# A change to a kernel

A Trainium2 kernel in Tile. Each change is traced through the code before it is run; then its result is given, and at the end why.

## The inputs

The reference program's inputs, by name, type and shape:

~~~text
x: float32 [4, 512, 512]
ctx_2048: float32 [4, 64, 512]
itok_Sx4_0_63: int32 [512, 4]
g_xattn: float32 [2]
g_ffn: float32 [2]
L0_xattn_desc_router: float32 [64, 512]
L0_xattn_W_q: float32 [512, 512]
L0_xattn_b_q: float32 [512]
L0_ffn_gate_w: float32 [32, 512]
L0_ffn_bias: float32 [32]
L0_ffn_w_gate: float32 [32, 256, 512]
L0_ffn_w_up: float32 [32, 256, 512]
L0_ffn_w_down: float32 [32, 512, 256]
L0_ffn_sg: float32 [256, 512]
L0_ffn_su: float32 [256, 512]
L0_ffn_sd: float32 [512, 256]
L1_ffn_router_w: float32 [8, 512]
L1_ffn_gate_w: float32 [8, 512, 352]
L1_ffn_up_w: float32 [8, 512, 352]
L1_ffn_down_w: float32 [8, 352, 512]
L1_ffn_s_gate_w: float32 [512, 704]
L1_ffn_s_gate_b: float32 [704]
L1_ffn_s_up_w: float32 [512, 704]
L1_ffn_s_up_b: float32 [704]
L1_ffn_s_down_w: float32 [704, 512]
L1_ffn_s_down_b: float32 [512]
~~~

## The kernel

This version passes the check below. Parts that the changes do not touch are left out, as marked.

~~~python
import math
from contextlib import ExitStack
import concourse.bass as bass
import concourse.tile as tile
from concourse import mybir
from concourse._compat import with_exitstack
from concourse.masks import make_identity
F32 = mybir.dt.float32
I32 = mybir.dt.int32
AF = mybir.ActivationFunctionType
ALU = mybir.AluOpType
AX = mybir.AxisListType
PSUM = bass.MemoryType.PSUM
DRAM = bass.MemoryType.DRAM
P = 128
B, S, D = 4, 512, 512
T = B * S
NT = T // P
TB = S // P
DC = D // P
N = 64
KSET = 4
HEADS = 16
HD = D // HEADS
# ... lines 25 to 27 left out
HC = CAP - P
NT2 = 3 * E0 // 2
NSLOT = E0 * CAP
E1, I1 = 8, 352
NT4 = (2 * T + E1 * (P - 1)) // P
NTS = 2 * T // P + E1 // 2
NCOL4 = E1 * T // P
NROW = 9
NYK = 7
NW = 3
WROW = 2 * DC * I1
GROUPS = [[TB * b + g for b in range(B)] for g in range(TB)]
EARLY = 2
PLACE = {t: (g, j) for g, ts in enumerate(GROUPS) for j, t in enumerate(ts)}
EPS = 1e-5
BIG = 3.0e38
SENT = -3.3e38
HIT = 3.3e38
EXP = [1.000000032258689, 0.4999999419164143, 0.16666430800008777, 0.041668004726484326,
       0.008374195651311374, 0.0013843606757282282]
ATANH = [2.0000000079251326, 0.6666631453227477, 0.4002491838338203, 0.2796046659571802,
# ... lines 49 to 58 left out
):
    nc = tc.nc
    V, A, G, PE = nc.vector, nc.scalar, nc.gpsimd, nc.tensor
    const = ctx.enter_context(tc.tile_pool(name="const", bufs=1))
    dram = ctx.enter_context(tc.tile_pool(name="dram", bufs=1, space=DRAM))
    sm = ctx.enter_context(tc.tile_pool(name="sm", bufs=2))
    work = ctx.enter_context(tc.tile_pool(name="work", bufs=2))
    ps_t = ctx.enter_context(tc.tile_pool(name="ps_t", bufs=2, space=PSUM))
    ps = ctx.enter_context(tc.tile_pool(name="ps", bufs=2, space=PSUM))
    h_dram = dram.tile([T, D + E0], F32, name="h_dram")
    y_dram = dram.tile([NSLOT + P, D], F32, name="y_dram")
    cnt_dram = dram.tile([(NT + 1) * E0, P], F32, name="cnt_dram")
    h4_dram = dram.tile([T, D], F32, name="h4_dram")
    slot_dram = dram.tile([E1 * T, 2], F32, name="slot_dram")
    y4_dram = dram.tile([2 * T, D], F32, name="y4_dram")
    xs = [const.tile([P, D], F32, name=f"x{t}") for t in range(NT)]
    lnT = [const.tile([P, DC, S], F32, name=f"lnT{g}") for g in range(B)]
    descT_sb = const.tile([P, DC, N], F32, name="descT_sb")
    nc.sync.dma_start(out=descT_sb, in_=descT)
    wq_sb = []
    for ec in range(DC):
        wq = work.tile([P, D], F32, name=f"wq{ec}", tag="row", bufs=NROW)
        nc.sync.dma_start(out=wq, in_=w_q[ec * P : (ec + 1) * P, :])
        wq_sb.append(wq)
    itok_sb = const.tile([P, TB, KSET], I32, name="itok_sb")
    nc.sync.dma_start(out=itok_sb, in_=itok.rearrange("(s p) k -> p s k", p=P))
    bq_sb = const.tile([P, DC], F32, name="bq_sb")
    nc.sync.dma_start(out=bq_sb, in_=b_q)
    gx = const.tile([P, 2], F32, name="gx")
    nc.sync.dma_start(out=gx, in_=g_xattn.partition_broadcast(P))
    gf = const.tile([P, 2], F32, name="gf")
    nc.sync.dma_start(out=gf, in_=g_ffn.partition_broadcast(P))
    ctx_sb = const.tile([P, B // 2, D], F32, name="ctx_sb")
    gate0_sb = const.tile([P, DC, E0], F32, name="gate0_sb")
    bias0_sb = const.tile([P, E0], F32, name="bias0_sb")
    gate1_sb = const.tile([P, DC, E1], F32, name="gate1_sb")
# ... lines 95 to 108 left out
    ident = const.tile([P, P], F32, name="ident")
    make_identity(nc, ident)
    ones = const.tile([P, P], F32, name="ones")
    V.memset(ones, 1.0)
    tri = const.tile([P, P], F32, name="tri")
# ... lines 114 to 117 left out
    inv_n = const.tile([P, P], F32, name="inv_n")
    V.memset(inv_n, 1.0 / N)
    tokid = const.tile([P, NT], I32, name="tokid")
    G.iota(tokid, pattern=[[P, NT]], base=0, channel_multiplier=1)
    tok1 = const.tile([P, NT], F32, name="tok1")
    G.tensor_scalar(tok1, tokid, 1.0, None, ALU.add)
    scope12 = ExitStack()
    sm12 = scope12.enter_context(tc.tile_pool(name="sm12", bufs=1))
    tri1 = sm12.tile([P, P], F32, name="tri1")
    G.tensor_tensor(tri1, tri, ident, ALU.add)
    ident2 = sm12.tile([P, N], F32, name="ident2")
    G.tensor_tensor(ident2, ident[:, :N], ident[:, N:], ALU.add)
    iota_i = sm12.tile([P, N], I32, name="iota_i")
    G.iota(iota_i, pattern=[[1, N]], base=0, channel_multiplier=0)
    iota_f = sm12.tile([P, N], F32, name="iota_f")
    G.tensor_copy(iota_f, iota_i)
    NQ = NT2 // 3
    slot_no = const.tile([P, NQ, 3], F32, name="slot_no")
# ... lines 136 to 140 left out
    odd = const.tile([P, NQ, 3], F32, name="odd")
# ... lines 142 to 144 left out
    expert_i = sm12.tile([P, NQ, 3], I32, name="expert_i")
    G.iota(expert_i, pattern=[[2, NQ], [0, 3]], base=0, channel_multiplier=0)
    expert = const.tile([P, NQ, 3], F32, name="expert")
    G.tensor_copy(expert, expert_i)
    G.tensor_tensor(expert, expert, odd, ALU.add)
    neg4e = const.tile([P, NQ, 3], F32, name="neg4e")
    G.tensor_scalar(neg4e, expert, -float(P // E0), None, ALU.mult)
    zrow_i = sm12.tile([P, NQ, 2], I32, name="zrow_i")
    G.iota(zrow_i, pattern=[[-3 * P, NQ], [-2 * P, 2]], base=NSLOT, channel_multiplier=1)
    zrow = sm12.tile([P, NQ, 2], F32, name="zrow")
    G.tensor_copy(zrow, zrow_i)
    back = sm12.tile([P, NQ, 2], F32, name="back")
    G.memset(back, 0.0)
    G.memset(back[:, :, 1], float(CAP))
    wbuf = [const.tile([P, WROW + 3 * D], F32, name=f"wbuf{w}") for w in range(NW)]
    def rsqrt_near(y, w, a):
        q = w[1]
        V.tensor_scalar(y.bitcast(I32), a.bitcast(I32), -0.5, 1597463007.0, ALU.mult, ALU.add)
        V.tensor_tensor(w[0], y, y, ALU.mult)
        V.tensor_tensor(w[0], w[0], a, ALU.mult)
        V.tensor_scalar(q, w[0], 0.375, -1.25, ALU.mult, ALU.add)
        V.tensor_tensor(q, q, w[0], ALU.mult)
        V.scalar_tensor_tensor(y, q, 1.875, y, ALU.add, ALU.mult)
    def rsqrt(a, n, tag):
        y = sm.tile([P, n], F32, name=f"rs_{tag}", tag=f"rs_{n}")
        w = sm.tile([P, 2, n], F32, name=f"rw_{tag}", tag=f"rw_{n}")
        rsqrt_near(y, (w[:, 0], w[:, 1]), a)
        w = w[:, 0]
        V.tensor_tensor(w, y, y, ALU.mult)
        V.scalar_tensor_tensor(w, w, -0.5, a, ALU.mult, ALU.mult)
        V.scalar_tensor_tensor(y, w, 1.5, y, ALU.add, ALU.mult)
        return y
    def exp_parts(e, c, m, q):
        magic = 12582912.0
        V.tensor_scalar(c, c, -87.0, None, ALU.max)
        V.tensor_scalar(m, c, 1.4426950408889634, magic, ALU.mult, ALU.add)
        V.tensor_scalar(m, m, magic, None, ALU.subtract)
        V.scalar_tensor_tensor(c, m, -0.693359375, c, ALU.mult, ALU.add)
        V.scalar_tensor_tensor(c, m, 2.12194440e-4, c, ALU.mult, ALU.add)
        V.tensor_scalar(q, c, EXP[-1], None, ALU.mult)
        for a in EXP[-2::-1]:
            V.scalar_tensor_tensor(q, q, a, c, ALU.add, ALU.mult)
        V.tensor_scalar(c.bitcast(I32), m, 127.0, 8388608.0, ALU.add, ALU.mult)
        V.scalar_tensor_tensor(e, q, 1.0, c, ALU.add, ALU.mult)
    def exp_neg(e, a, n, tag):
        m = sm.tile([P, n], F32, name=f"em_{tag}", tag=f"em_{tag}")
        q = sm.tile([P, n], F32, name=f"eq_{tag}", tag=f"eq_{tag}")
        exp_parts(e, a, m, q)
    def transposed(dst, src, name, part=slice(0, P)):
        pt = ps_t.tile([P, DC, P], F32, name=name, tag="pt")
        for c in range(DC):
            PE.transpose(pt[:, c, :], src[:, c * P : (c + 1) * P], ident)
        A.copy(dst, pt[:, :, part])
    def top_picks(s, k, width, v8, rep, mr):
        n = s.shape[1]
        for j in range(n):
            V.max(out=v8[:, j, :], in_=s[:, j, :width])
        V.tensor_copy(rep[:, :, :k], v8[:, :, :k])
        for j in range(n):
            V.match_replace(
                out=mr[:, j, :], in_to_replace=rep[:, j, :], in_values=s[:, j, :], imm_value=HIT
            )
    before = ExitStack()
    ENG = mybir.EngineType
    before.enter_context(tc.manual_schedule(engines={ENG.PE, ENG.DVE, ENG.Activation}))
    inv_sqrt_d = 1.0 / math.sqrt(D)
    NP = 2 * TB
    def tiles2(p):
        return [GROUPS[2 * p + a][k] for k in range(B) for a in range(2)]
    zero = work.tile([P, D], F32, name="zero", tag="row", bufs=NROW)
    G.memset(zero, 0.0)
    full = sm12.tile([E0, P], F32, name="full")
# ... lines 217 to 220 left out
    chain = sm12.tile([P, 7, NP * E0], F32, name="chain")
    flat = chain.rearrange("p a n -> p (a n)")
    itok_f = sm12.tile([P, TB, KSET], F32, name="itok_f")
    V.tensor_copy(itok_f, itok_sb)
    mask, bm = chain[:, 0, :].rearrange("p (g n) -> p g n", n=N), sm12.tile([P, TB, N], F32, name="bm")
# ... lines 226 to 232 left out
    pm = ps.tile([P, D], F32, name="pm", tag="g")
# ... lines 234 to 239 left out
    pb = ps.tile([1, N], F32, name="pb", tag="u")
# ... lines 241 to 244 left out
    msum = sm12.tile([P, 1], F32, name="msum")
    mrow = work.tile([P, D], F32, name="mrow", tag="sg")
# ... lines 247 to 249 left out
    bq_desc = sm12.tile([1, N], F32, name="bq_desc")
    V.tensor_copy(bq_desc, pb)
    pmt = ps.tile([P, DC + 1, N], F32, name="pmt", tag="u")
# ... lines 253 to 255 left out
    mT = sm12.tile([P, DC, N], F32, name="mT")
# ... lines 257 to 261 left out
    s1 = sm12.tile([P, NP, N + 6], F32, name="s1")
    G.memset(s1[:, :, N:], SENT)
    v1, rep1 = [sm12.tile([P, NP, 8], F32, name=n) for n in ("v1", "rep1")]
    G.memset(rep1, SENT)
    PARTS = [[0], [1], [2, 3]]
    stats1, scores1, wa1, gates1 = {}, {}, {}, {}
    def tiles1(u):
        return [t for g in PARTS[u] for t in GROUPS[g]]
    def look1(u):
        n = len(tiles1(u))
        s6 = sm12.tile([P, n, 6], F32, name=f"s61_{u}", tag="s61")
        mv = stats1[u] = sm12.tile([P, n, 2], F32, name=f"mv1_{u}", tag=f"mv1_{u}")
        for j, t in enumerate(tiles1(u)):
            V.bn_stats(s6[:, j, :], xs[t])
            V.bn_aggr(mv[:, j, :], s6[:, j, :])
    def score1(p):
        pss = ps.tile([P, S], F32, name=f"pss{p}", tag="g")
# ... lines 279 to 284 left out
        sT = work.tile([P, S], F32, name=f"sT{p}", tag="sg")
        A.copy(sT, pss)
        scores1[p] = ps_t.tile([P, B, 2 * N], F32, name=f"pst{p}", tag="pt")
        for k in range(B):
            PE.transpose(scores1[p][:, k, :], sT[:, k * P : (k + 1) * P], ident)
    def pick1(u):
        na = len(PARTS[u])
        n = B * na
        a = sm12.tile([P, 5, n], F32, name=f"a1_{u}", tag="a1", bufs=2)
# ... lines 294 to 314 left out
        wa = wa1[u] = sm12.tile([P, n, N], F32, name=f"wa{u}", tag=f"wa{n}")
# ... lines 316 to 319 left out
    norms2 = [sm12.tile([P, 5, NP], F32, name=f"n2_{p}") for p in range(2)]
    def mix1(u):
# ... lines 322 to 324 left out
        pw = ps_t.tile([P, na, 2, P], F32, name=f"pw{u}", tag="pt")
# ... lines 326 to 329 left out
        wT = work.tile([P, 2, 2, P], F32, name=f"wT{u}", tag="xnT", bufs=3)
        A.copy(wT[:, :na], pw)
        def sums(kk, a):
            for r in range(2):
                k = 2 * kk + r
                j, i = B * a + k, 2 * k + off + a
                t = tiles1(u)[j]
                po = ps.tile([P, D], F32, name=f"po1_{t}", tag="ou"[(kk * na + a) % 2])
                h = slice(r * N, (r + 1) * N)
                PE.matmul(po, lhsT=wT[h, a, kk, :], rhs=ctx_sb[h, kk, :], start=True, stop=True)
                V.scalar_tensor_tensor(
                    xs[t], po, gates1[u][:, j : j + 1], xs[t], ALU.mult, ALU.add, accum_out=a5[:, 4, i : i + 1]
                )
        def means(c):
            V.tensor_scalar(a5[:, 0, c], a5[:, 4, c], -1.0 / D, None, ALU.mult)
        def squares(i):
            t = tiles2(p)[i]
            sq = work.tile([P, S], F32, name=f"sq{t}", tag="sg")
            A.activation(sq, xs[t], AF.Square, bias=a5[:, 0, i : i + 1], accum_out=a5[:, 1, i : i + 1])
# ... lines 349 to 357 left out
    def cols(t):
        g, j = PLACE[t]
        return lnT[g][:, :, j * P : (j + 1) * P]
    def norm2(p):
        nm, ss, va, nb, _ = [norms2[p][:, j, :] for j in range(5)]
        V.tensor_scalar(va, ss, 1.0 / D, EPS, ALU.mult, ALU.add)
        rs = rsqrt(va, NP, f"b{p}")
        V.tensor_tensor(nb, nm, rs, ALU.mult)
        norms2[p] = rs, nb
    def turn2(p):
        rs, nb = norms2[p]
        for j, t in enumerate(tiles2(p)):
            h = work.tile([P, D], F32, name=f"h{t}", tag="row", bufs=NROW)
            V.tensor_scalar(h, xs[t], rs[:, j : j + 1], nb[:, j : j + 1], ALU.mult, ALU.add)
            nc.sync.dma_start(out=h_dram[t * P : (t + 1) * P, :D], in_=h)
            transposed(cols(t), h, f"pth{t}")
    lgs = {}
    def logits2(p):
        pl = ps.tile([P, S], F32, name=f"pl{p}", tag="u")
# ... lines 377 to 382 left out
        lT = work.tile([P, S], F32, name=f"lT{p}", tag="sg")
        A.copy(lT[: 2 * E0, :], pl[: 2 * E0, :])
        plt = ps_t.tile([P, B, 2 * E0], F32, name=f"plt{p}", tag="pt")
        for k in range(B):
            PE.transpose(plt[:, k, :], lT[: 2 * E0, k * P : (k + 1) * P], ident[: 2 * E0, : 2 * E0])
        lgs[p] = sm12.tile([P, NP * E0], F32, name=f"lg{p}", tag="lg", bufs=2)
        A.copy(lgs[p], plt.rearrange("p k e -> p (k e)"))
    s2 = sm12.tile([P, NP, E0 + 2], F32, name="s2")
    G.memset(s2[:, :, E0:], SENT)
    v2, rep2 = [sm12.tile([P, NP, 8], F32, name=n) for n in ("v2", "rep2")]
    G.memset(rep2, SENT)
    sel2 = sm12.tile([P, B, TB, E0], F32, name="sel2")
    rows2 = sm12.tile([P, B, TB, E0], F32, name="rows2")
    G.memset(rows2[:, :, 0, :], 0.0)
    def gate2(p):
        lg, (w, u, z, c, m, q, _) = lgs[p], [chain[:, j, :] for j in range(7)]
# ... lines 399 to 433 left out
        r = sm12.tile([P, NP], F32, name=f"r2_{p}", tag="r2")
# ... lines 435 to 437 left out
        wts = sm12.tile([P, B, 2, E0], F32, name=f"wts{p}", tag="wts")
# ... lines 439 to 444 left out
    def load_w0(w, wgu_d, wd_d):
        wgu = wbuf[w % NW][:, : 2 * DC * I0].rearrange("p (c i) -> p c i", c=DC)
        wd = wbuf[w % NW][:, 2 * DC * I0 :][:, : I0 // P * D].rearrange("p (c d) -> p c d", d=D)
        nc.sync.dma_start(out=wgu, in_=wgu_d)
        nc.sync.dma_start(out=wd, in_=wd_d)
        return wgu, wd
    lim = const.tile([P, 2], F32, name="lim")
# ... lines 452 to 455 left out
    def shared0(g, wgu, wd, early):
        it = work.tile([P, I0 // P, S], F32, name=f"it0s_{g}", tag="it")
        for ic in range(I0 // P):
            pg = ps.tile([P, S], F32, name=f"pg0s_{g}_{ic}", tag="g")
            pu = ps.tile([P, S], F32, name=f"pu0s_{g}_{ic}", tag="u")
# ... lines 461 to 466 left out
            sg = work.tile([P, 512], F32, name=f"sg0s_{g}_{ic}", tag="sg")
            A.activation(sg, pg, AF.Silu)
            if early:
                A.mul(it[:, ic, :], pu, gf[:, 0:1])
                G.tensor_tensor(it[:, ic, :], it[:, ic, :], sg, ALU.mult)
                G.tensor_scalar(it[:, ic, :], it[:, ic, :], lim[:, 0:1], lim[:, 1:2], ALU.min, ALU.max)
            else:
                V.scalar_tensor_tensor(it[:, ic, :], sg, gf[:, 0:1], pu, ALU.mult, ALU.mult)
                V.tensor_scalar(it[:, ic, :], it[:, ic, :], lim[:, 0:1], lim[:, 1:2], ALU.min, ALU.max)
            yield
        for j, t in enumerate(GROUPS[g]):
            po = ps.tile([P, D], F32, name=f"po0s_{t}", tag="o")
            if early:
                PE.matmul(po, lhsT=ident, rhs=xs[t], start=True, stop=False)
            for ic in range(I0 // P):
                PE.matmul(
                    po, lhsT=it[:, ic, j * P : (j + 1) * P], rhs=wd[:, ic, :],
                    start=(ic == 0 and not early), stop=(ic == I0 // P - 1),
                )
# ... lines 486 to 489 left out
            yield
    def run(steps):
        for _ in steps:
            pass
    ws0 = load_w0(0, wsgu0, wsd0)
    mix = [mix1(u) for u in range(len(PARTS))]
    score1(0)
    look1(0)
    run(pick1(0))
    look1(1)
    next(mix[0])
    next(mix[0])
    score1(1)
    run(pick1(1))
    look1(2)
    next(mix[1])
# ... lines 506 to 509 left out
    turn2(0)
    run(pick)
    logits2(0)
    for _ in range(2):
# ... lines 514 to 521 left out
    turn2(1)
    run(route0)
    logits2(1)
    run(early0)
    next(early1)
    next(early1)
    for _ in range(4):
        next(route1)
    upto = sm12.tile([P, B + 1, E0], F32, name="upto")
    G.memset(upto[:, 0, :], 0.0)
    row_sum = sm12.tile([P, B, E0], F32, name="row_sum")
# ... lines 533 to 536 left out
    ptot = ps.tile([P, NT, E0], F32, name="ptot", tag="g")
    prior = rows2.rearrange("p k j e -> p (k j) e")
    PE.matmul(ptot[:, : NT - 1, :], lhsT=ones, rhs=prior[:, 1:, :], start=True, stop=True)
    PE.matmul(ptot[:, NT - 1, :], lhsT=ones, rhs=upto[:, B, :], start=True, stop=True)
    run(route1)
    pcnt = ps.tile([P, B, P], F32, name="pcnt", tag="u")
    for k in range(B):
        PE.matmul(pcnt[:, k, :], lhsT=sel2[:, k, :, :], rhs=tri1, start=True, stop=False)
        PE.matmul(pcnt[:, k, :], lhsT=rows2[:, k, :, :], rhs=ones, start=False, stop=True)
    counts = work.tile([P, B, P], F32, name="counts", tag="row", bufs=NROW)
    A.copy(counts, pcnt)
    nc.sync.dma_start(out=cnt_dram[: NT * E0, :].rearrange("(k p) t -> p k t", p=P), in_=counts)
    ppos = ps.tile([P, NT, E0], F32, name="ppos", tag="o")
# ... lines 550 to 552 left out
    in_tile = sm12.tile([P, 2, E0], F32, name="in_tile")
# ... lines 554 to 556 left out
    lookf = sm12.tile([P, NQ, 3], F32, name="lookf")
# ... lines 558 to 561 left out
    look2 = const.tile([P, NT2], I32, name="look2")
    V.tensor_copy(look2, lookf.rearrange("p q r -> p (q r)"))
    tok2 = const.tile([P, NT2], F32, name="tok2")
# ... lines 565 to 569 left out
    get2 = const.tile([P, NT2], I32, name="get2")
    rows_of = const.tile([P, NT, 8], I32, name="rows_of")
# ... lines 572 to 583 left out
    V.tensor_tensor(key2, key2, kept2, ALU.mult)
    run(early1)
    before.close()
    by_hand = ExitStack()
# ... lines 588 to 590 left out
    def views4(w):
        wgu = wbuf[w % NW][:, :WROW].rearrange("p (a c i) -> p a c i", a=2, c=DC)
        return wgu, wbuf[w % NW][:, WROW:].rearrange("p (c d) -> p c d", d=D)
    chunks = [(0, P), (P, P), (2 * P, I1 - 2 * P)]
    def load_shared4(u, w):
        wgu, wd = views4(w)
        nc.sync.dma_start(out=wgu[:, 0], in_=wsg1[u])
        nc.sync.dma_start(out=wgu[:, 1], in_=wsu1[u])
        wd_d = wsd1[u]
        nc.sync.dma_start(out=wd[:, 0:2, :], in_=wd_d[0 : 2 * P, :].rearrange("(c p) d -> p c d", p=P))
        nc.sync.dma_start(out=wd[: I1 - 2 * P, 2, :], in_=wd_d[2 * P :, :])
        if u == 0:
            nc.sync.dma_start(out=wd[I1 - 2 * P : I1 - 2 * P + 1, 2, :], in_=sdb1[None, :])
    W4 = 2 + E0
    W5 = W4 + 1 + NTS
    weights, rows0, xbTs, sgs, its = {}, {}, {}, {}, {}
    def parts0(i):
        q, r = divmod(i, 3)
        if r == 1:
            return [(slice(0, HC), 2 * q), (slice(HC, P), 2 * q + 1)]
        return [(slice(0, P), 2 * q + r // 2)]
    def weights0(i):
        for _, e in parts0(i):
            if e not in weights:
                weights[e] = load_w0(1 + e, wgu0[e], wd0[e])
    FIND = [range(0, 2), range(2, 4)] + [range(i, i + 4) for i in range(4, NT2, 4)]
    found = {}
    def find0(k):
        found[k] = work.tile([P, 4, P], F32, name=f"found{k}", tag="xn")
        for j, i in enumerate(FIND[k]):
            G.indirect_dma_start(
                out=found[k][:, j, :],
                out_offset=None,
                in_=cnt_dram[:, :],
                in_offset=bass.IndirectOffsetOnAxis(ap=look2[:, i : i + 1], axis=0),
                bounds_check=(NT + 1) * E0 - 1,
                oob_is_err=False,
            )
            yield
    def count0(k):
        c, n, f = slice(FIND[k][0], FIND[k][-1] + 1), len(FIND[k]), found.pop(k)
        V.tensor_tensor(f[:, :n], f[:, :n], slots2[:, c, None].to_broadcast([P, n, P]), ALU.is_le)
        tok = tok2[:, c]
        ct = sm.tile([P, 4], F32, name=f"ct{k}", tag="ct")
        V.tensor_reduce(ct[:, :n], f[:, :n], AX.X, ALU.add)
        V.tensor_tensor(tok, tok, ct[:, :n], ALU.add)
        V.tensor_scalar(get2[:, c], tok, float(T - 1), None, ALU.min)
    def get0(i):
        rows0[i] = work.tile([P, D + E0], F32, name=f"xb{i}", tag="row", bufs=NROW)
        G.indirect_dma_start(
            out=rows0[i],
            out_offset=None,
            in_=h_dram[:, :],
            in_offset=bass.IndirectOffsetOnAxis(ap=get2[:, i : i + 1], axis=0),
            bounds_check=T - 1,
            oob_is_err=False,
        )
    def in0(i):
        xbTs[i] = work.tile([P, DC, P], F32, name=f"xbT{i}", tag="xnT", bufs=3)
        transposed(xbTs[i], rows0[i], f"ptb{i}")
    def up0(i):
        xbT, xb = xbTs.pop(i), rows0.pop(i)
        gu = ps.tile([P, 2 * I0], F32, name=f"gu{i}", tag="g")
# ... lines 654 to 659 left out
        sg = work.tile([P, 512], F32, name=f"sgb{i}", tag="sg")
# ... lines 661 to 666 left out
    def turn0(i):
        pt = ps.tile([P, I0 // P, P], F32, name=f"ptj{i}", tag="u")
        sg = sgs.pop(i)
        for ic in range(I0 // P):
            PE.transpose(pt[:, ic, :], sg[:, ic * P : (ic + 1) * P], ident)
        its[i] = work.tile([P, I0 // P, P], F32, name=f"itb{i}", tag="it")
        A.copy(its[i], pt)
    def down0(i):
        it = its.pop(i)
        po = ps.tile([P, D], F32, name=f"pob{i}", tag="o")
        for ic in range(I0 // P):
            for p_, e in parts0(i):
                PE.matmul(
                    po[p_, :], lhsT=it[:, ic, p_], rhs=weights[e][1][:, ic, :],
                    start=(ic == 0), stop=(ic == I0 // P - 1),
                )
        y = work.tile([P, D], F32, name=f"y{i}", tag="row", bufs=NROW)
        V.tensor_copy(y, po)
        return y
    def mean3(b):
        pmn = ps.tile([P, D], F32, name=f"pmn{b}", tag="o")
        h = slice(b % 2 * N, (b % 2 + 1) * N)
        PE.matmul(pmn, lhsT=inv_n[h, :], rhs=ctx_sb[h, b // 2, :], start=True, stop=True)
        for t in range(b * TB, (b + 1) * TB):
            n = N if t % TB == TB - 1 else P
            V.scalar_tensor_tensor(xs[t][:n, :], pmn[:n, :], gx[:n, 1:2], xs[t][:n, :], ALU.mult, ALU.add)
    for i in range(3):
        weights0(i)
    for k in range(2):
        run(find0(k))
    count0(0)
    get0(0)
# ... lines 699 to 701 left out
    get0(3)
    run(find0(2))
    k2 = sm12.tile([P, NT, 8], F32, name="k2")
    for t in range(NT):
# ... lines 706 to 735 left out
    c4 = ctx.enter_context(tc.tile_pool(name="c4", bufs=1))
    sm4 = ctx.enter_context(tc.tile_pool(name="sm4", bufs=2))
    TURN = [0, 1, 3, 2]
    T2 = 2 * TB
    s4, mr4 = [[c4.tile([P, T2, E1 + 6], F32, name=f"{n}_{i}") for i in range(2)] for n in ("s4", "mr4")]
    v84, rep4 = [[c4.tile([P, T2, 8], F32, name=f"{n}_{i}") for i in range(2)] for n in ("v84", "rep4")]
    sel4 = [c4.tile([P, T2, E1], F32, name=f"sel4_{i}") for i in range(2)]
# ... lines 743 to 745 left out
    prior4 = c4.tile([P, NT + 1, E1], F32, name="prior4")
    G.memset(prior4[:, 0, :], 0.0)
    base_i = c4.tile([P, E1], I32, name="base_i")
    G.iota(base_i, pattern=[[-T, E1]], base=E1 * T, channel_multiplier=0)
    base4 = c4.tile([P, E1], F32, name="base4")
    G.tensor_copy(base4, base_i)
    ent = c4.tile([P, NT, 2, 2], F32, name="ent")
    ent_i = c4.tile([P, NT, 2], I32, name="ent_i")
# ... lines 754 to 761 left out
    cmask = c4.tile([P, N], F32, name="cmask")
# ... lines 763 to 767 left out
    tile_i = c4.tile([P, NT4], I32, name="tile_i")
    G.iota(tile_i, pattern=[[1, NT4]], base=0, channel_multiplier=0)
    stats4 = [sm4.tile([P, TB, 2], F32, name=f"mv4_{g}", tag=f"mv4_{g}", bufs=1) for g in range(B)]
    def look4(t):
        g, j = PLACE[t]
        s6 = sm4.tile([P, 6], F32, name=f"s64_{t}", tag="s64")
        V.bn_stats(s6, xs[t])
        V.bn_aggr(stats4[g][:, j, :], s6)
    def sums4():
        todo = [(t, k) for g in TURN for t in GROUPS[g] for k in range(K0)]
        coming = {}
        def gather1(n):
            t, k = todo[n]
            coming[n] = c4.tile([P, D], F32, name=f"yk{t}_{k}", tag="yk", bufs=NYK)
            G.indirect_dma_start(
                out=coming[n],
                out_offset=None,
                in_=y_dram[:, :],
                in_offset=bass.IndirectOffsetOnAxis(ap=rows_of[:, t, k : k + 1], axis=0),
                bounds_check=NSLOT + P - 1,
                oob_is_err=False,
            )
# ... lines 790 to 799 left out
    def scales4(g, js, tag):
        mv, n = stats4[g][:, js], len(range(TB)[js])
        a = sm4.tile([P, 2, TB], F32, name=f"va4_{tag}", tag="va4", bufs=3)
        V.tensor_scalar(a[:, 0, :n], mv[:, :, 1], EPS, None, ALU.add)
        rs = rsqrt(a[:, 0, :n], n, f"ln4_{tag}")
        V.scalar_tensor_tensor(a[:, 1, :n], mv[:, :, 0], -1.0, rs, ALU.mult, ALU.mult)
        return rs, a[:, 1, :n]
    rows4n = {}
    def norm4(g):
        rs, nb = scales4(g, slice(0, TB), f"d{g}")
        for j, t in enumerate(GROUPS[g]):
            rows4n[t] = work.tile([P, D], F32, name=f"xn4_{t}", tag="row", bufs=NROW)
            A.activation(rows4n[t], xs[t], AF.Identity, bias=nb[:, j : j + 1], scale=rs[:, j : j + 1])
            A.dma_start(out=h4_dram[t * P : (t + 1) * P, :], in_=rows4n[t])
    def turn_in4(g):
        for t in GROUPS[g]:
            transposed(cols(t), rows4n.pop(t), f"pt4_{t}")
    def logits4(g):
        pl = ps.tile([P, TB, E1], F32, name=f"pl4_{g}", tag="u")
# ... lines 819 to 839 left out
    def places4(i):
        pos = ps.tile([P, T2, E1], F32, name=f"pos4_{i}", tag="u")
        PE.matmul(pos, lhsT=tri, rhs=sel4[i], start=True, stop=False)
        PE.matmul(pos, lhsT=ones, rhs=prior4[:, i * T2 : (i + 1) * T2, :], start=False, stop=True)
        return pos
    def route4(i, pos):
        s, v8, sel = s4[i], v84[i], sel4[i]
        key = sm4.tile([P, T2, E1], F32, name=f"key4_{i}", tag="key4", bufs=1)
# ... lines 848 to 851 left out
        k8 = sm4.tile([P, T2, 8], F32, name=f"k84_{i}", tag="k84", bufs=1)
        for j in range(T2):
            V.max(out=k8[:, j, :], in_=key[:, j, :])
        slot = sm4.tile([P, T2, 2], I32, name=f"slot4_{i}", tag="slot4")
        V.tensor_scalar(slot, k8[:, :, 0:2], -1.0, float(E1 * T), ALU.mult, ALU.add)
        p = sm4.tile([P, T2, E1], F32, name=f"p4_{i}", tag="p4", bufs=1)
        a = sm4.tile([P, T2, E1], F32, name=f"a4_{i}", tag="a4", bufs=1)
# ... lines 859 to 861 left out
        r = sm4.tile([P, T2], F32, name=f"r4_{i}", tag="r4")
# ... lines 863 to 866 left out
        tiles = [(g, j) for g in TURN[2 * i : 2 * i + 2] for j in range(TB)]
# ... lines 868 to 885 left out
    gb_sb = c4.tile([P, 2, 3], F32, name="gb_sb")
    ub_sb = c4.tile([P, 2, 3], F32, name="ub_sb")
    nc.sync.dma_start(out=gb_sb, in_=sgb1)
    nc.sync.dma_start(out=ub_sb, in_=sub1)
    def keys3(b):
        kb = c4.tile([P, DC, 4, N], F32, name=f"kb{b}", tag="kb", bufs=2)
        vb = c4.tile([P, HEADS // 2, 2, HD], F32, name=f"vb{b}", tag="vb", bufs=2)
        nc.sync.dma_start(out=kb, in_=kblk[b])
        nc.sync.dma_start(out=vb, in_=vblk[b])
        return kb, vb
# ... lines 896 to 898 left out
    cneg = c4.tile([P, N], F32, name="cneg")
    V.tensor_scalar(cneg, cmask, 1.0, 10000.0, ALU.subtract, ALU.mult)
    inv_sqrt_hd = 1.0 / math.sqrt(HD)
    def stage3(pair):
# ... lines 903 to 907 left out
        for j, t in enumerate(last):
            q = work.tile([P, D], F32, name=f"q{t}", tag="xn")
# ... lines 910 to 912 left out
        qT2 = work.tile([P, 2, DC, N], F32, name=f"qT{pair}", tag="xnT", bufs=3)
# ... lines 914 to 917 left out
        at = lnT[B - 1][:, 0:2, :].rearrange("p c (h k) -> p (c h) k", k=N)
        aT = lnT[B - 1][:, 2:4, :].rearrange("p c (r m) -> p (c r) m", m=P)
        pqs = []
        for half in range(2):
            pq = ps.tile([P, 8, N], F32, name=f"pq{pair}_{half}", tag="g")
# ... lines 923 to 937 left out
        mx = sm.tile([P, HEADS], F32, name=f"mx{pair}", tag="mx")
# ... lines 939 to 946 left out
        for half in range(2):
            pt = ps_t.tile([P, 4, P], F32, name=f"pta{pair}_{half}", tag="pt")
# ... lines 949 to 953 left out
        for j, b in enumerate(bs):
            pa = ps.tile([P, D], F32, name=f"pa{b}", tag="o")
# ... lines 956 to 965 left out
    def shared4(u, w, g):
        wgu, wd = views4(w)
        it = work.tile([P, 3, S], F32, name=f"it1_{u}_{g}", tag="it")
        extra = 1 if u == 0 else 0
        if extra:
            V.memset(it[I1 - 2 * P : I1 - 2 * P + 1, 2, :], 1.0)
        for ic, (i0, ni) in enumerate(chunks):
            pg = ps.tile([P, S], F32, name=f"pg1_{u}_{g}_{ic}", tag="g")
            pu = ps.tile([P, S], F32, name=f"pu1_{u}_{g}_{ic}", tag="u")
            for a, p_ in enumerate((pg, pu)):
                for c in range(DC):
                    PE.matmul(
                        p_[:ni, :], lhsT=wgu[:, a, c, i0 : i0 + ni], rhs=lnT[g][:, c, :],
                        start=(c == 0), stop=(c == DC - 1),
                    )
            yield
            sg = work.tile([P, S], F32, name=f"sg1_{u}_{g}_{ic}", tag="sg")
            A.activation(sg[:ni, :], pg[:ni, :], AF.Silu, bias=gb_sb[:ni, u, ic : ic + 1])
            V.scalar_tensor_tensor(
                it[:ni, ic, :], pu[:ni, :], ub_sb[:ni, u, ic : ic + 1], sg[:ni, :], ALU.add, ALU.mult
            )
            yield
        for j, t in enumerate(GROUPS[g]):
            po = ps.tile([P, D], F32, name=f"po1_{u}_{t}", tag="o")
            for ic, (_, ni) in enumerate(chunks):
                k = ni + (extra if ic == 2 else 0)
                PE.matmul(
                    po, lhsT=it[:k, ic, j * P : (j + 1) * P], rhs=wd[:k, ic, :],
                    start=(ic == 0), stop=(ic == 2),
                )
            V.scalar_tensor_tensor(xs[t], po, gf[:, 1:2], xs[t], ALU.mult, ALU.add)
            if u == 1:
                nc.sync.dma_start(out=out[t * P : (t + 1) * P, :], in_=xs[t])
            yield
    queue = ExitStack()
    queue.enter_context(tc.manual_schedule(engines={ENG.Pool}))
    d0, d1, d2, d3 = dense = [shared4(0, W4, g) for g in range(B)]
    att0, att1 = [stage3(pair) for pair in range(2)]
    late2, late3 = [shared0(g, *ws0, False) for g in (2, 3)]
    sums = sums4()
    def step(gen, n=1):
        for _ in range(n):
            next(gen)
    def more(n):
        step(sums, n)
    for late, ahead in ((late2, (3, 1, 1, 1, 1, 0)), (late3, (6, 2, 1, 1, 1, 2))):
        for n in ahead:
            step(late)
            more(n)
        if late is late2:
            more(8)
    norm4(0)
    turn_in4(0)
    more(7)
    step(d0)
    more(7)
    step(d0, 2)
    more(4)
    step(d0, 2)
    more(6)
    step(d0)
    more(4)
    step(d0)
    norm4(1)
    for n in (1, 1, 2):
        step(d0)
        more(n)
    take = logits4(0)
    turn_in4(1)
    step(d1)
    more(3)
    take()
    more(7)
    step(att0)
    step(d1, 2)
    more(5)
    step(att0)
    step(d1, 2)
    more(5)
    step(att0)
    step(d1)
    more(1)
    step(att0)
    step(d1, 2)
    step(att0)
    step(d1, 2)
    step(att0)
    more(3)
    step(att1)
    step(att0)
    take = logits4(1)
    step(att1)
    take()
    step(att1)
    more(2)
    pos = places4(0)
    step(att1)
    more(3)
    step(att1, 2)
    scatter0 = route4(0, pos)
    step(att1)
    for t in GROUPS[3]:
        look4(t)
    norm4(3)
    turn_in4(3)
    take = logits4(3)
    step(d3)
    more(7)
    take()
    step(d3, 2)
    more(7)
    step(d3, 2)
    for _ in sums:
        pass
    scatter0()
    step(d3)
    norm4(2)
    step(d3, 4)
    turn_in4(2)
    take = logits4(2)
    step(d2)
    take()
    pos = places4(1)
    step(d2, 2)
    route4(1, pos)()
    queue.close()
    total4 = ps.tile([P, E1], F32, name="total4", tag="u")
    PE.matmul(total4, lhsT=ones, rhs=prior4[:, NT, :], start=True, stop=True)
    plan = c4.tile([P, 2, E1], F32, name="plan")
    magic = 12582912.0
    ntl, first = plan[:, 0, :], plan[:, 1, :]
    V.tensor_scalar(ntl, total4, 1.0 / P, 0.5 - 1.0 / (2 * P), ALU.mult, ALU.add)
    V.tensor_scalar(ntl, ntl, magic, magic, ALU.add, ALU.subtract)
    V.memset(first, 0.0)
    for e in range(1, E1):
        V.tensor_tensor(first[:, e : e + 1], first[:, e - 1 : e], ntl[:, e - 1 : e], ALU.add)
    eid = c4.tile([P, NT4], F32, name="eid")
    same = c4.tile([P, NT4], F32, name="same")
    tile_f = c4.tile([P, NT4], F32, name="tile_f")
    tile_c = c4.tile([P, NT4], F32, name="tile_c")
    V.tensor_copy(tile_f, tile_i)
    V.tensor_copy(tile_c, tile_i)
    part_f = c4.tile([P, 1], F32, name="part_f")
    V.tensor_copy(part_f, tokid[:, 0:1])
    V.tensor_scalar(eid, tile_f, first[:, 1:2], None, ALU.is_ge)
    for e in range(2, E1):
        V.scalar_tensor_tensor(eid, tile_f, first[:, e : e + 1], eid, ALU.is_ge, ALU.add)
    used_f = c4.tile([P, 1], F32, name="used_f")
    V.tensor_tensor(used_f, first[:, E1 - 1 :], ntl[:, E1 - 1 :], ALU.add)
    used = c4.tile([P, 1], I32, name="used")
    V.tensor_copy(used, used_f)
    V.memset(same, 0.0)
    V.tensor_tensor(same[:, NW:NTS], eid[:, NW:NTS], eid[:, : NTS - NW], ALU.is_equal)
    V.tensor_scalar(eid, eid, float(P), part_f, ALU.mult, ALU.add)
    V.tensor_scalar(ntl, ntl, -1.0, float(T // P), ALU.mult, ALU.add)
    column, more = tile_f, c4.tile([P, NT4], F32, name="more")
    for e in range(1, E1):
        V.tensor_scalar(more, tile_c, first[:, e : e + 1], ntl[:, e - 1 : e], ALU.is_ge, ALU.mult)
        V.tensor_tensor(column, column, more, ALU.add)
    pick4 = c4.tile([P, NT4], F32, name="pick4")
    V.tensor_scalar(pick4, column, part_f, None, ALU.is_equal)
    step(d2)
    step(d2, 5)
    tab4 = c4.tile([P, P, 2], F32, name="tab4")
    nc.sync.dma_start(out=tab4, in_=slot_dram.rearrange("(c p) k -> c p k", p=P))
    pslot = ps.tile([P, 2, NT4], F32, name="pslot", tag="u")
    for k in range(2):
        PE.matmul(pslot[:, k, :], lhsT=tab4[:, :, k], rhs=pick4, start=True, stop=True)
    slots = c4.tile([P, 2, NT4], F32, name="slots")
    V.tensor_copy(slots, pslot)
    gat4 = c4.tile([P, NT4], I32, name="gat4")
    put4 = c4.tile([P, NT4], I32, name="put4")
    gatf, putf = column, pick4
    V.tensor_scalar(gatf, slots[:, 0, :], 1.0, 1.0, ALU.max, ALU.subtract)
    V.tensor_scalar(putf, gatf, float(T), -float(T), ALU.is_ge, ALU.mult)
    V.tensor_tensor(gat4, gatf, putf, ALU.add)
    V.tensor_scalar(putf, slots[:, 0, :], 0.0, float(4 * T), ALU.is_equal, ALU.mult)
    V.scalar_tensor_tensor(put4, slots[:, 0, :], -1.0, putf, ALU.add, ALU.add)
    wrow = c4.tile([P, NT4], I32, name="wrow")
    V.scalar_tensor_tensor(wrow, same, float(4 * E1 * P), eid, ALU.mult, ALU.add)
    run(d2)
    def gather(out_, src, idx, n):
        G.indirect_dma_start(
            out=out_,
            out_offset=None,
            in_=src[:, :],
            in_offset=bass.IndirectOffsetOnAxis(ap=idx, axis=0),
            bounds_check=n - 1,
            oob_is_err=False,
        )
    xrs, xrTs, sgs, its = {}, {}, {}, {}
    at4 = [W4 + 1 + i if i < NTS else W5 + 1 + (i - NTS) % 2 for i in range(NT4)]
    def weights4(i):
        wgu, wd = views4(at4[i])
        gather(wgu.rearrange("p a c i -> p (a c i)"), wgu1, wrow[:, i : i + 1], E1 * P)
        gather(wd.rearrange("p c d -> p (c d)"), wd1, wrow[:, i : i + 1], E1 * P)
    def rows4(i):
        xrs[i] = work.tile([P, D], F32, name=f"xr{i}", tag="row", bufs=NROW)
        gather(xrs[i], h4_dram, gat4[:, i : i + 1], T)
    def in4(i):
        xrTs[i] = work.tile([P, DC, P], F32, name=f"xrT{i}", tag="xnT", bufs=3)
        transposed(xrTs[i], xrs.pop(i), f"ptr{i}")
    def up4(i):
        (wgu, _), xbT = views4(at4[i]), xrTs.pop(i)
        pg = ps.tile([P, I1], F32, name=f"pgr{i}", tag="g")
        pu = ps.tile([P, I1], F32, name=f"pur{i}", tag="u")
        for a, p_ in enumerate((pg, pu)):
            for c in range(DC):
                PE.matmul(p_, lhsT=xbT[:, c, :], rhs=wgu[:, a, c, :], start=(c == 0), stop=(c == DC - 1))
        sg = work.tile([P, 512], F32, name=f"sgr{i}", tag="sg")
        A.activation(sg[:, :I1], pg, AF.Silu)
        V.scalar_tensor_tensor(sg[:, :I1], pu, slots[:, 1, i : i + 1], sg[:, :I1], ALU.mult, ALU.mult)
        sgs[i] = sg
    def turn4(i):
        pt = ps_t.tile([P, 3, P], F32, name=f"pti{i}", tag="pt")
        it = work.tile([P, 3, P], F32, name=f"itr{i}", tag="it")
        sg = sgs.pop(i)
        for ic, (i0, ni) in enumerate(chunks):
            PE.transpose(pt[:ni, ic, :], sg[:, i0 : i0 + ni], ident)
        A.copy(it[:, 0:2, :], pt[:, 0:2, :])
        A.copy(it[: I1 - 2 * P, 2, :], pt[: I1 - 2 * P, 2, :])
        its[i] = it
    def down4(i):
        (_, wd), it = views4(at4[i]), its.pop(i)
        po = ps.tile([P, D], F32, name=f"por{i}", tag="o")
        for ic, (i0, ni) in enumerate(chunks):
            PE.matmul(po, lhsT=it[:ni, ic, :], rhs=wd[:ni, ic, :], start=(ic == 0), stop=(ic == 2))
        yr = work.tile([P, D], F32, name=f"yr{i}", tag="row", bufs=NROW)
        V.tensor_copy(yr, po)
        d = G.indirect_dma_start(
            out=y4_dram[:, :],
            out_offset=bass.IndirectOffsetOnAxis(ap=put4[:, i : i + 1], axis=0),
            in_=yr,
            in_offset=None,
            bounds_check=2 * T - 1,
            oob_is_err=False,
        )
        tc.declare_no_dep(d.ins, group="y4", reason="rows are distinct")
        tc.add_to_no_dep_group("y4", d.ins)
    for i in range(4):
        rows4(i)
    for i in range(NW - 1):
        weights4(i)
    in4(0)
    up4(0)
    weights4(NW - 1)
    in4(1)
    turn4(0)
    for i in range(NTS):
        if i + 1 < NTS:
            up4(i + 1)
        if i + 2 < NTS:
            in4(i + 2)
        if i + 4 < NTS:
            rows4(i + 4)
        down4(i)
        if i + NW < NTS:
            weights4(i + NW)
        elif i + NW == NTS:
            load_shared4(1, W5)
        if i + 1 < NTS:
            turn4(i + 1)
    by_hand.close()
    with tc.If(nc.values_load(used[0:1, :], min_val=0, max_val=NT4) > NTS):
        for i in range(NTS, NT4):
            weights4(i)
            rows4(i)
            in4(i)
            up4(i)
            turn4(i)
            down4(i)
    for t in [t for ts in GROUPS for t in ts]:
        for k in range(2):
            yr = work.tile([P, D], F32, name=f"y4_{t}_{k}", tag="row", bufs=NROW)
            nc.sync.dma_start(out=yr, in_=y4_dram[k * T + t * P : k * T + (t + 1) * P, :])
            V.tensor_tensor(xs[t], xs[t], yr, ALU.add)
    for g in range(B):
        for _ in shared4(1, W5, g):
            pass
def _host_layout(i):
    import numpy as np
    def k_major(w):
        w = np.asarray(w)
        *lead, k, m = w.shape
        w = w.reshape(*lead, k // P, P, m)
        return np.ascontiguousarray(np.moveaxis(w, -3, -2))
    def t(w):
        return np.swapaxes(np.asarray(w), -1, -2)
    def halves(w):
        w = np.asarray(w)
        return np.moveaxis(w.reshape(w.shape[0], 2, I1), 1, 0)
    def beside(g, u):
        return np.concatenate([t(g), t(u)], axis=-1)
    def by_chunk(v):
        v = np.pad(np.asarray(v).reshape(2, I1), ((0, 0), (0, 3 * P - I1)))
        return np.ascontiguousarray(v.reshape(2, 3, P).transpose(2, 0, 1))
    c = np.ascontiguousarray
    ctxs = np.asarray(i["ctx_2048"])
    kblk = np.zeros((B, 4, HD, DC, 4, N), ctxs.dtype)
    vblk = np.zeros((B, 2, N, HEADS // 2, 2, HD), ctxs.dtype)
    for j in range(4):
        kblk[:, j, :, :, j] = ctxs.reshape(B, N, DC, 4, HD)[:, :, :, j].transpose(0, 3, 2, 1)
    for j in range(2):
        vblk[:, j, :, :, j] = ctxs.reshape(B, N, HEADS // 2, 2, HD)[:, :, :, j]
    kblk = kblk.reshape(B, P, DC, 4, N)
    vblk = vblk.reshape(B, P, HEADS // 2, 2, HD)
    return {
        "x": c(np.asarray(i["x"]).reshape(T, D)),
        "xT": c(np.asarray(i["x"]).reshape(B, TB, P, DC, P).transpose(1, 4, 3, 0, 2).reshape(B, P, DC, S)),
        "ctx": c(ctxs),
        "kblk": c(kblk),
        "vblk": c(vblk),
        "itok": c(np.asarray(i["itok_Sx4_0_63"])),
        "g_xattn": c(np.asarray(i["g_xattn"])),
        "g_ffn": c(np.asarray(i["g_ffn"])),
        "descT": k_major(t(i["L0_xattn_desc_router"])),
        "w_q": c(np.asarray(i["L0_xattn_W_q"])),
        "b_q": c(np.asarray(i["L0_xattn_b_q"]).reshape(DC, P).T),
        "gate0T": k_major(t(i["L0_ffn_gate_w"])),
        "bias0": c(np.asarray(i["L0_ffn_bias"])),
        "wgu0": k_major(beside(i["L0_ffn_w_gate"], i["L0_ffn_w_up"])),
        "wd0": k_major(t(i["L0_ffn_w_down"])),
        "wsgu0": k_major(beside(i["L0_ffn_sg"], i["L0_ffn_su"])),
        "wsd0": k_major(t(i["L0_ffn_sd"])),
        "gate1T": k_major(t(i["L1_ffn_router_w"])),
        "wgu1": c(
            np.stack([k_major(i["L1_ffn_gate_w"]), k_major(i["L1_ffn_up_w"])], axis=2).reshape(E1 * P, WROW)
        ),
        "wd1": k_major(
            np.pad(np.asarray(i["L1_ffn_down_w"]), ((0, 0), (0, 3 * P - I1), (0, 0)))
        ).reshape(E1 * P, 3 * D),
        "wsg1": k_major(halves(i["L1_ffn_s_gate_w"])),
        "wsu1": k_major(halves(i["L1_ffn_s_up_w"])),
        "wsd1": c(np.asarray(i["L1_ffn_s_down_w"]).reshape(2, I1, D)),
        "sgb1": by_chunk(i["L1_ffn_s_gate_b"]),
        "sub1": by_chunk(i["L1_ffn_s_up_b"]),
        "sdb1": c(np.asarray(i["L1_ffn_s_down_b"])),
    }
def kernel(**inputs):
    import concourse.bacc as _bacc
    from concourse.bass_utils import run_bass_kernel_spmd as _run
    nc = _bacc.Bacc("TRN2", target_bir_lowering=False, num_devices=1)
    arrays, args = {}, []
    for name, a in _host_layout(inputs).items():
        arrays[f"in_{name}_dram"] = a
        args.append(
            nc.dram_tensor(f"in_{name}_dram", a.shape, mybir.dt.from_np(a.dtype), kind="ExternalInput").ap()
        )
    args.append(nc.dram_tensor("out_0_dram", (T, D), F32, kind="ExternalOutput").ap())
    with tile.TileContext(nc) as tc:
        flamingo_gated(tc, *args)
    r = _run(nc, [arrays], core_ids=[0])
    return r.results[0]["out_0_dram"].reshape(B, S, D)
~~~

## The check

Each version is built for the chip and then run in the instruction-level simulator with its race detector on. The run must end, and the outputs must be finite and agree with the reference within bounds. A version can fail by a data race, a semaphore race, a deadlock, NaN or inf, wrong values, a read of memory that it has not written, or a refusal by the build. The simulator fills memory that was never written with NaN and refuses most reads of bytes that still belong to an earlier tile. Tile gives a tile its slot at its first write; tiles of one tag take their slots in the order in which the code first writes them, while other ready work may be reordered; a deadlock over slots is found when the kernel is built.

## Change 1, to the kernel above

~~~diff
--- before.py
+++ after.py
@@ -1176,9 +1176,9 @@
         A.activation(sg[:, :I1], pg, AF.Silu)
         V.scalar_tensor_tensor(sg[:, :I1], pu, slots[:, 1, i : i + 1], sg[:, :I1], ALU.mult, ALU.mult)
         sgs[i] = sg
-    def turn4(i):
+    def turn4(i, tag="it"):
         pt = ps_t.tile([P, 3, P], F32, name=f"pti{i}", tag="pt")
-        it = work.tile([P, 3, P], F32, name=f"itr{i}", tag="it")
+        it = work.tile([P, 3, P], F32, name=f"itr{i}", tag=tag)
         sg = sgs.pop(i)
         for ic, (i0, ni) in enumerate(chunks):
             PE.transpose(pt[:ni, ic, :], sg[:, i0 : i0 + ni], ident)
@@ -1202,6 +1202,7 @@
         )
         tc.declare_no_dep(d.ins, group="y4", reason="rows are distinct")
         tc.add_to_no_dep_group("y4", d.ins)
+    after = [shared4(1, W5, g) for g in range(B)]
     for i in range(4):
         rows4(i)
     for i in range(NW - 1):
@@ -1218,6 +1219,8 @@
             in4(i + 2)
         if i + 4 < NTS:
             rows4(i + 4)
+        if i + 1 == NTS:
+            step(after[0])
         down4(i)
         if i + NW < NTS:
             weights4(i + NW)
@@ -1225,6 +1228,7 @@
             load_shared4(1, W5)
         if i + 1 < NTS:
             turn4(i + 1)
+    step(after[0], 3)
     by_hand.close()
     with tc.If(nc.values_load(used[0:1, :], min_val=0, max_val=NT4) > NTS):
         for i in range(NTS, NT4):
@@ -1232,16 +1236,15 @@
             rows4(i)
             in4(i)
             up4(i)
-            turn4(i)
+            turn4(i, "xn")
             down4(i)
     for t in [t for ts in GROUPS for t in ts]:
         for k in range(2):
             yr = work.tile([P, D], F32, name=f"y4_{t}_{k}", tag="row", bufs=NROW)
             nc.sync.dma_start(out=yr, in_=y4_dram[k * T + t * P : k * T + (t + 1) * P, :])
             V.tensor_tensor(xs[t], xs[t], yr, ALU.add)
-    for g in range(B):
-        for _ in shared4(1, W5, g):
-            pass
+    for steps in after:
+        run(steps)
 def _host_layout(i):
     import numpy as np
     def k_major(w):
~~~

### Trace

1. The hunks, in order.
- `turn4(i, tag="it")`: the SBUF tile `itr{i}`, [128, 3, 128] F32, takes its pool tag from an argument.
- `after = [shared4(1, W5, g) ...]`: four generators are made earlier than the loop that used to make them.
- In the loop, at `i + 1 == NTS`, `step(after[0])` runs before `down4(i)`. It touches PSUM tags "g" and "u", `wbuf` and `lnT[0]`.
- After the loop, `step(after[0], 3)` runs before `by_hand.close()`. It touches tags "sg", "it", "g" and "u".
- In the `tc.If`, `turn4(i, "xn")` moves the tile to tag "xn".
- The closing loop becomes `run(steps)` over `after`.

2. Constants. T = 2048, so NTS = 2*2048/128 + 4 = 36 and NT4 = (4096 + 8*127)//128 = 5112//128 = 39. The main loop runs i = 0..35, the If body i = 36, 37, 38. NW = 3 and W5 = W4 + 37.

3. Does creating the generators early read anything early? `shared4` contains `yield`, so its body, `views4(w)` included, runs only at the first `next`. `step` is still the function `def step(gen, n=1)`; the later rebinding in the printed lines is of `more`, by `column, more = tile_f, ...`, and `step` calls only `next`. The loop variable `steps` is another name. `run` iterates a part-used generator from where it stopped, so no work is lost or doubled.

4. What four steps cover. For u = 1, `extra` is 0, so no memset. Step 1 is the 8 matmuls of ic = 0 into `pg`, `pu`. Step 2 is Silu into `sg` and the VectorE write of `it[:, 0, :]`. Step 3 is the matmuls of ic = 1, and step 4 their Silu and `it[:, 1, :]`. Left for after the If are ic = 2 (96 columns), the down matmuls and the `xs` update. At the If no PSUM tile and no `sg` of this generator is pending a read; only `it` stays live.

5. Are the weights in place at step 1? `load_shared4(1, W5)` is issued when `i + NW == NTS`, i = 33, two trips before i = 35. It writes `wbuf[W5 % 3]`. Tile 33 had at4 = W4 + 34, and W4 + 37 is the same buffer. The load comes after `up4(33)` (issued on trip 32) and `down4(33)` in the code, so its writes wait for those reads, and the matmuls of step 1 wait for the DMA writes through the tracked accesses to `wbuf`. Tiles 34 and 35 are in the other two buffers. No later line before the If writes this one.

6. Can PE reach step 1 and wait in a cycle? PE order near the end is down4(33), turn4(34), up4(35), down4(34), turn4(35), shared step 1, down4(35). (up4(35) runs at i = 34 before down4(34).) The load needs down4(33), already earlier on PE, and earlier uses of that buffer. It does not need down4(35). The wait is only a delay.

7. PSUM slots at the end. Printed tags "g", "u", "o" in `ps` and "pt" in `ps_t` each have 2 slots. Step 1 takes one "g" and one "u" slot, whose previous holders are up to tile 34's `pg`/`pu`, read by that tile's Silu and multiply, which come before. `down4(35)` between step 1 and step 2 uses "o" alone. Steps 3 and 4 use the next "g" and "u", after tile 35's were read by `up4(35)`. Everything waited for lies earlier in the code, so no cycle arises here. Each [128, 512] F32 output is one 2 KiB bank, the limit that the Trainium skill's PSUM page gives for one matmul, and each accumulation group is alone in its tile.

8. Tag "it" with 2 slots before the If. The last holders are itr34 (written on trip 33) and itr35 (written on trip 34). The new tile's first write is in step 2, after `down4(35)` was issued. It takes itr34's slot, released after down4(34). Its 3*512*4 = 6144 bytes match earlier `it1_0_g` tiles of this tag, so the tag does not grow.

9. Tag "it" over the If. The suspicion: the live tile holds one of two slots while the body wants three more, and its last readers come after the If. If those three rotated over both slots, the body would wait for something that follows it. The changed body calls `turn4(i, "xn")`, so nothing in the If asks for "it". Every other tag in the body, "row", "xnT", "g", "u", "sg", "pt", "o", has no holder that ends after the If. This is closed.

10. Tag "xn" in the If. Its printed users are `found{k}`, [128, 4, 128], and `q{t}`, [128, 512], both 2048 bytes. The new tile is 1536 bytes and fits. Those users are consumed by `count0` and by stage3's transposes (partly left out), long before. itr36 and itr37 take two slots; itr38 takes the one freed by `down4(36)`, inside the body before turn4(38). If a hidden `bufs` differs from 2 that is not shown, but even one slot would serve the sequential body.

11. Unwritten bytes under the new tag. `turn4` writes `it[:, 0:2, :]` and `it[:96, 2, :]`. `down4` reads `it[:ni, ic, :]` with ni = 128, 128, 96. All bytes read were written under the new tile.

12. Does the If overwrite what `after[0]` still needs? `weights4(36..38)` writes W5 + 1, W5 + 2, W5 + 1, which modulo 3 are the two buffers other than W5's. ic = 2 and the down matmuls later read W5's intact. `lnT[0]` was written by `turn_in4(0)`; the overlay in stage3 is on `lnT[B - 1]`, and the If does not write `lnT`.

13. Are the results the same? The four steps do not read or write `xs`. The `xs[t]` updates and the output DMAs remain after the y4 additions, since `run(steps)` follows that loop. The `it` columns written before the If are combined with ic = 2 afterwards: chunk 2 writes `it[:96, 2, :]`, and the down matmul reads 96 rows of it. `sdb1` belongs to u = 0, as before.

14. The remaining generators. after[1]'s `it` takes the other "it" slot, free since down4(35); after[2] takes after[0]'s, whose matmuls come first in the code. No generator but after[0] was started early.

15. Engine neighbours and operands. Silu on ScalarE reads PSUM with an SBUF bias; VectorE's one tensor input from PSUM is `pu`, with `sg` in SBUF, within the one-PSUM-input rule. VectorE runs the yr35 copy before stt0, which depends on down4(35) and nothing later. No existing wait was removed.

16. Weighing. The riskiest new access is `it` held open over the If, and it is closed by `turn4(i, "xn")` together with stopping at four steps, where the PSUM tiles have been read. The early weight read is closed by `load_shared4(1, W5)` at i = 33. No fault was found; the forecast is that the version passes, with some doubt left about how the builder treats a pool tile that lives across an If.

Verdict before the run: it passes the check (chance of passing: 88 in 100).

### Result

The version passed the check. It also gave the right result on a Trainium2 chip.

## Why change 1 passed

A near version deadlocked:

~~~text
DeadlockException: Deadlock detected!
Tile pgr36_6382 (needed by I-6364, BassTileConditionalBlock from kernel.py::1233) is waiting for a slot of tag 'g' of pool 'ps' (bufs=2); only 1 of that tag's slots is held (by pg1_1_0_1_6339), but this control-flow block can't start until as many are free as its body uses.
If the tiles on a line above must be live at the same time, raise bufs= for their tag or give some of them another tag.
  line 1318, in kernel: with tile.TileContext(nc) as tc:
~~~

From that version to this one:

~~~diff
--- before.py
+++ after.py
@@ -1177,7 +1177,7 @@
         V.scalar_tensor_tensor(sg[:, :I1], pu, slots[:, 1, i : i + 1], sg[:, :I1], ALU.mult, ALU.mult)
         sgs[i] = sg
-    def turn4(i):
+    def turn4(i, tag="it"):
         pt = ps_t.tile([P, 3, P], F32, name=f"pti{i}", tag="pt")
-        it = work.tile([P, 3, P], F32, name=f"itr{i}", tag="it")
+        it = work.tile([P, 3, P], F32, name=f"itr{i}", tag=tag)
         sg = sgs.pop(i)
         for ic, (i0, ni) in enumerate(chunks):
@@ -1229,5 +1229,5 @@
         if i + 1 < NTS:
             turn4(i + 1)
-    step(after[0], 2)
+    step(after[0], 3)
     by_hand.close()
     with tc.If(nc.values_load(used[0:1, :], min_val=0, max_val=NT4) > NTS):
@@ -1237,5 +1237,5 @@
             in4(i)
             up4(i)
-            turn4(i)
+            turn4(i, "xn")
             down4(i)
     for t in [t for ts in GROUPS for t in ts]:
~~~

The risk is a tile that stays live across the `tc.If`. The message states the deciding rule: a control-flow block cannot start until as many slots of a tag are free as its body uses.

In the body, `up4` asks for tags "g" and "u" for tiles 36, 37 and 38, so it uses both slots of "g". The near version ended with `step(after[0], 2)`. With the step inside the loop that is three steps, and the third issues the matmuls of `ic` = 1 into `pg1_1_0_1`. Its Silu follows the next `yield`, so it came after the block. The block waited for a slot held by that tile, and its reader came behind the block.

`step(after[0], 3)` runs the fourth step: `A.activation` reads `pg` and `V.scalar_tensor_tensor` reads `pu`. No PSUM tile of the generator is then open.

The generator's `it` stays live, because `ic` = 2 and the down matmuls come after the block. `turn4(i, "xn")` takes the body off tag "it", whose pool has `bufs=2`. The message names only tag "g". That "it" would have blocked the near version too is likely by the same rule, but not run alone.

The trace in hindsight. The forecast was right. Steps 4 and 9 decided it: after four steps no `pg`, `pu` or `sg` is pending, and only `it` outlives the block, under a tag the body no longer uses. The near run bears out step 4, since one step fewer left `pg1_1_0_1` held. Step 9 foresaw the cycle as slots rotating inside the body; the message gives the stricter form, that the block does not start at all. Step 10 rests partly on the left-out parts of `stage3`, and step 16 left open how the builder treats a tile live across an `If`. The pass settles both for this version.

To carry over. When work is started before a `tc.If` and finished after it, list each tile still live at the block, and check that every tag the body uses has as many free slots as the body needs, the PSUM tiles of a half-run step included.
